# A change to a kernel

A Trainium2 kernel in raw Bass. Each change is traced through the code before it is run; then its result is given, and at the end why.

## The inputs

The reference program's inputs, by name, type and shape:

~~~text
x: float32 [6250, 256]
src: int32 [100000]
dst: int32 [100000]
edge_weight: float32 [100000]
L0_mix_Wqkv: float32 [768, 256]
L0_mix_bqkv: float32 [768]
L0_mix_Wproj: float32 [256, 256]
L0_mix_bproj: float32 [256]
L0_mix_temperature: float32 [1, 8, 1, 1]
L0_ffn_gate_w: float32 [256, 16]
L0_ffn_gate_b: float32 [16]
L0_ffn_w1: float32 [16, 256, 512]
L0_ffn_b1: float32 [16, 512]
L0_ffn_w2: float32 [16, 512, 256]
L0_ffn_b2: float32 [16, 256]
L0_ffn_gamma: float32 [256]
L0_ffn_beta: float32 [256]
~~~

## The kernel

This version passes the check below. Parts that the changes do not touch are left out, as marked.

~~~python
from contextlib import ExitStack
import concourse.bass as bass
from concourse import mybir
ALU = mybir.AluOpType
ACT = mybir.ActivationFunctionType
AX = mybir.AxisListType
F32 = mybir.dt.float32
I32 = mybir.dt.int32
BF16 = mybir.dt.bfloat16
U32 = mybir.dt.uint32
P = 128
N = 6250
E = 100000
C = 256
H, D = 8, 32
X = 16
F = 512
FC = F // P
NT = 50
NP = NT * P
EB = 8
GB = 12
NBK = 49
CT = 16
NCH = 49
ET = NCH * CT
assert ET * P >= E and NBK * P >= N
NB = 112
NRB = NB * EB // 64
assert NB * EB * P >= E + NBK * (2 * P - 1) and NRB * 64 == NB * EB
DUMMY = 1024 * P
CW = CT * P + P
WID = NBK * CT
TG = 112
NTG = WID // TG
assert TG * NTG == WID and TG % CT == 0
BEND = [7, 14, 21, 28, 35, 42, 47, 49]
OHA = 6
CAP = (ET + 4) * P
LW = DUMMY + NBK * CAP
BIG = 16384
DW = 48
NK = NBK
QB = 4
NQB = (NK + QB - 1) // QB
SKIP = 6
KE = 4
# ... lines 48 to 54 stand in the diff
U = 5
NU = NT // U
R = NP + P
ZW = C + 4
FT = 116
FTL = FT + 4
assert FT >= (2 * NP + X * (P - 1)) // P
ZR = X * R + 20 * P
def width(b):
    return min(QB, NK - QB * b)
def batch_of(c):
    return sum(c >= end for end in BEND)
def first_edge(z):
    if z >= 2 * NQB:
        return EP
    if z >= 2 * (NQB - 1):
        left = EP - KP - 2 * PER * (NQB - 1)
        return EP - left + (z % 2) * (left // 2)
    return KP + PER * z
def pair_order():
    order = [("edge", e) for e in range(KP)]
    for z in range(2 * NQB):
        mine = [("edge", e) for e in range(first_edge(z), first_edge(z + 1))]
        if z and z % 2 == 0:
            mine.insert(0, ("proj", QB * (z // 2 - 1)))
            mine.insert(2, ("proj", QB * (z // 2 - 1) + 2))
        order += mine
    order.append(("proj", NK - 1))
    return {what: i for i, what in enumerate(order)}
ORDER = pair_order()
PAIRS = len(ORDER)
def program(nc, x, srcT, dstT, wT, wqkvT, bqkv, wprojT, bproj, temp, gate_w, gate_b, w1, b1T, w2, b2,
            gamma, beta, out):
    with ExitStack() as ctx:
        def sb(name, shape, dt=F32):
            return ctx.enter_context(nc.sbuf_tensor(name, shape, dt))
        def sem(name):
            return ctx.enter_context(nc.semaphore(name))
        def sems(name, n):
# ... lines 94 to 101 left out
        bkt_dram = nc.dram_tensor("bkt_dram", [NRB, 64], I32).ap()
# ... lines 103 to 131 left out
        big = sb("big", [P, 2 * X * 1024])
        used = [0]
        def part(shape, dt=F32):
            n = 1
            for k in shape[1:]:
                n *= k
            a = big[:, used[0]:used[0] + n]
            used[0] += n
            if dt != F32:
                a = a.bitcast(dt)
            if len(shape) == 3:
                a = a.rearrange("p (a b) -> p a b", a=shape[1])
            if len(shape) == 4:
                a = a.rearrange("p (a b c) -> p a b c", a=shape[1], b=shape[2])
            return a
# ... lines 147 to 157 left out
        assert 15 * P <= 3 * NB * EB
        dstA = part([P, NB * EB], I32)
        locA = part([P, NB * EB])
        wA = part([P, NB * EB])
        iotaP = part([P, P])
        either = used[0]
        wqkv = part([P, 2, 3 * C])
        bqkv_b = part([P, 2 * C])
        scratch0 = used[0]
        qkvb = part([P, 2 * C])
        sq = part([P, 2 * C])
        ss = part([P, 2 * H])
        nrm = part([P, 2 * H])
        rn = part([P, 2 * H])
        kd = [part([P, H, DW]) for _ in range(2)]
        KX = 1 + 2 * P
        kx = [part([P, 2, KX]) for _ in range(2)]
        vb = [part([P, C]) for _ in range(2)]
        kk0 = part([P, H, 16, D])
        over = used[0]
        used[0] = either
        fin = [part([P, 512]) for _ in range(2)]
        ling = [part([P, 386]) for _ in range(2)]
        selT = part([P, 4, P])
        m2T = [part([P, 4, P]) for _ in range(2)]
        m16 = [part([P, P]) for _ in range(2)]
        linT = [part([P, P]) for _ in range(2)]
        gram = [part([P, P]) for _ in range(2)]
        gvec = [part([P, 1]) for _ in range(2)]
        cvec = [part([P, 1]) for _ in range(2)]
        qfree = used[0]
        used[0] = either
        dterm = part([P, 512])
        rden = part([P, 512])
        qT = [part([P, 512]) for _ in range(2)]
        assert used[0] <= either + 2308
        used[0] = qfree
        sqq = [part([P, 512]) for _ in range(2)]
        assert used[0] <= over - 4096
# ... lines 197 to 203 stand in the diff
        rows = big[:, ROW0:].rearrange("p (t c) -> p t c", t=NK)
        used[0] = late0
        rg = [part([P, P]) for _ in range(NRB)]
        assert used[0] <= ROW0
        win = [unsorted[:, P * k:P * (k + 1)] for k in range(14)]
        tailz = unsorted[:, 14 * P:15 * P]
        used[0] = scratch0
        wE = part([P, ET])
        bktB = part([P, ET // 2], BF16)
        packed = part([P, ET])
        iotaB = part([P, WID // 2], BF16).rearrange("p (b t) -> p b t", t=CT)
        Bm = [part([P, WID // 2], BF16).rearrange("p (b t) -> p b t", t=CT) for _ in range(2)]
        tri = part([P, WID // 2], BF16)
        bsel = part([P, NTG * NBK], BF16).rearrange("p (g m) -> p g m", g=NTG)
        onesB = part([P, P // 2], BF16)
        rankB = part([P, P // 2], BF16)
        ttS = [part([P, 4], BF16) for _ in range(2)]
        fold4 = part([P, 32])
        rawI = part([P, CT], I32)
        pkI = part([P, 2, CT], I32)
        pkF = [part([P, 2, CT]) for _ in range(2)]
        iotaC = part([P, CT])
        hit = part([P, CT, CT])
        lw = [part([P, CT, 2, CT]) for _ in range(2)]
        ohs0 = part([P, CT * P])
        ohs = [ohs0.rearrange("p (t s) -> p t s", t=CT), None]
        perm4 = [part([P, P]) for _ in range(2)]
        permC = [part([P, P]) for _ in range(2)]
        ntab = [part([P, 7, 2 * NBK]) for _ in range(2)]
        tab0 = used[0]
        cupI = part([P, 7, NBK], I32)
        ncolI = part([P, 7, NBK], I32)
        cend = part([P, 7, NBK])
        cbeg = part([P, 7, NBK])
        usel = part([P, 7, NBK])
        vsel = part([P, 7, NBK])
        msel = part([P, 7, NBK])
        reset = part([P, 7, NBK])
        brun = part([P, 8, NBK])
# ... lines 243 to 263 left out
        colj = part([P, NRB])
        rowj = part([P, NRB])
        row13 = part([P, NRB])
        bk13 = part([P, NRB])
        rpk = part([P, 2, 64], I32)
        assert used[0] <= ROW0, used[0]
        bk13I = sb("bk13I", [P, NRB], I32)
        idxr = sb("idxr", [P, NRB], I32)
# ... lines 272 to 274 left out
        sel13, sel13b = [ohs0[:, 1024 * m:1024 * m + NRB * NBK].rearrange("p (g b) -> p g b", g=NRB) for m in range(2)]
# ... lines 276 to 280 left out
        assert used[0] <= ROW0
# ... lines 282 to 300 left out
        tileB = late[0:1, 0:NB * EB].bitcast(I32)
# ... lines 302 to 349 left out
        ps_zT = [b6[:, 0:C], b7[:, 0:C]]
        ps_lg = [bank[0][:, 0:U * X], bank[3][:, 0:U * X]]
        ps_rk = bank[1][:, 0:U * X]
        ps_cnt = bank[2][:, 0:X]
        ps_hT = [bank[2], bank[3]]
        ps_y2 = [bqk[:, 0:C], bqk[:, 512:512 + C]]
        s_const = sem("s_const")
        s_cload = sem("s_cload")
        s_zz = sem("s_zz")
        s_rz = sem("s_rz")
        s_bp = sem("s_bp")
        s_bpe = sem("s_bpe")
        s_accb = sem("s_accb")
        s_B = sem("s_B")
        s_tt = sem("s_tt")
        s_ttS = sem("s_ttS")
        s_rank = sem("s_rank")
        s_tot = sem("s_tot")
        s_totS = sem("s_totS")
        s_pos = sem("s_pos")
        s_pk = sem("s_pk")
        s_oha0 = sem("s_oha0")
        s_oha = sem("s_oha")
        s_lw = sem("s_lw")
        s_perm = sem("s_perm")
        s_perm4 = sem("s_perm4")
        s_fold = sem("s_fold")
        s_foldS = sem("s_foldS")
        s_sort = sems("s_sort", 2)
        s_idxs = sem("s_idxs")
        s_win = sems("s_win", 7)
        s_scat = sem("s_scat")
        s_tailm = sem("s_tailm")
        s_idxt = sem("s_idxt")
        s_idxr = sem("s_idxr")
        s_rg = sems("s_rg", NRB // 2)
        s_rect = sem("s_rect")
        s_recs = sem("s_recs")
        s_bkt = sem("s_bkt")
# ... lines 389 to 394 stand in the diff
        s_act = sem("s_act")
        s_ask = sem("s_ask")
        s_xin = sems("s_xin", 2)
        s_xn = sem("s_xn")
        s_xnst = sem("s_xnst")
        s_d = sem("s_d")
        s_pair = sem("s_pair")
        s_gath = sems("s_gath", GB // 2)
        s_xTp = sem("s_xTp")
        s_xT = sem("s_xT")
        s_qkv = sem("s_qkv")
        s_bias = sem("s_bias")
        s_sq = sem("s_sq")
        s_kk = sem("s_kk")
        s_acc = sem("s_acc")
        s_mom = sem("s_mom")
        s_vb = sem("s_vb")
        s_qr = sem("s_qr")
        s_kx = sem("s_kx")
        s_kd = sem("s_kd")
        s_fin = sem("s_fin")
        s_finT = sem("s_finT")
        s_m2T = sem("s_m2T")
        s_corr = sem("s_corr")
        s_qT = sem("s_qT")
        s_qTc = sem("s_qTc")
        s_sel = sem("s_sel")
        s_feat = sem("s_feat")
        s_ym = sem("s_ym")
        s_R = sem("s_R")
        s_t = sem("s_t")
        s_den = sem("s_den")
        s_denr = sem("s_denr")
        s_o = sem("s_o")
        s_w = sem("s_w")
        s_gst = sem("s_gst")
        s_grt = sem("s_grt")
        s_gsc = sem("s_gsc")
        s_df = sem("s_df")
# ... lines 434 to 475 left out
        for what, i in ORDER:
# ... lines 477 to 479 left out
        def _(sp):
# ... lines 481 to 532 left out
            sp.dma_start(z_dram[X * R:, :].rearrange("(r p) c -> p r c", p=P),
                         padrow.unsqueeze(1).broadcast_to([P, 20, ZW])).then_inc(s_pz, 16)
# ... lines 535 to 579 left out
        def _(pool):
# ... lines 581 to 598 left out
            done(pool.iota(iotaP, [[1, P]], base=0, channel_multiplier=0, allow_small_or_imprecise_dtypes=True))
            done(pool.iota(iotaBf, [[1, NBK], [0, CT]], base=0, channel_multiplier=0, allow_small_or_imprecise_dtypes=True))
            done(pool.iota(pidx, [[0, 1]], base=0, channel_multiplier=1, allow_small_or_imprecise_dtypes=True))
            done(pool.iota(colj, [[64, NRB]], base=0, channel_multiplier=1, allow_small_or_imprecise_dtypes=True))
# ... lines 603 to 616 left out
            assert n[0] == NCONST
# ... lines 618 to 622 left out
            for m, end in enumerate(BEND):
# ... lines 624 to 632 left out
                if m == 0:
                    pool.wait_ge(s_bpe, 1)
                    pool.wait_ge(s_xn, NU)
                    for u in range(NU):
                        mine = acc[:, u * U:(u + 1) * U, :]
                        pool.tensor_tensor(mine, mine, bprojE.unsqueeze(1).broadcast_to([P, U, C]), ALU.add).then_inc(s_accb, 1)
# ... lines 639 to 655 left out
            for g in range(NRB):
# ... lines 657 to 659 left out
            pool.wait_ge(s_recs, NRB)
            pool.wait_ge(s_bktst, 16)
            pool.wait_ge(s_xnst, 16 * NU)
            for t in range(2 * EP):
                if t >= GB:
                    pool.wait_ge(s_pair, ORDER["edge", (t - GB) // 2] + 1)
# ... lines 666 to 688 left out
            for t in range(FT):
# ... lines 690 to 695 left out
                if 4 <= t < 4 + NT:
                    mine = acc[:, t - 4, :]
                    pool.tensor_tensor(mine, mine, beta_b[:], ALU.add).then_inc(s_xb, 1)
            pool.wait_ge(s_gb, 32)
            for u in range(NU):
                pool.wait_ge(s_fn, u + 1)
                pool.tensor_tensor(zc[u], zc[u], gamma_b.unsqueeze(1).broadcast_to([P, U, C]), ALU.mult).then_inc(s_gm, 1)
        @block.scalar
        def _(act):
# ... lines 705 to 720 left out
            def unit_root(u, q):
                answer(q, std5[:], mv[:, ds(u * U, U), 1:2].rearrange("p u o -> p (u o)"), ACT.Sqrt, bias=eps[:])
            def norm_rows(u):
                act.wait_ge(s_ask, 2 * u + 2)
                for j in range(min(U, NK - u * U)):
                    t = u * U + j
                    row = rows[:, ds(t, 1), :].rearrange("p o c -> p (o c)")
                    a = act.activation(row, acc[:, ds(t, 1), :].rearrange("p o c -> p (o c)"), ACT.Identity, scale=rstd[:, ds(t, 1)], bias=nbias[:, ds(t, 1)])
# ... lines 729 to 737 left out
                m = batch_of(c)
                act.wait_ge(s_tot, c + 1)
                if m >= 2:
                    act.wait_ge(s_idxs, m - 1)
                act.activation(ntab[m % 2][:, c - (BEND[m - 1] if m else 0), :], ps_tot, ACT.Copy).then_inc(s_totS, 1)
            def sort_perm(c):
                act.wait_ge(s_perm, c + 1)
                if c >= 2:
                    act.wait_ge(s_fold, c - 1)
                act.activation(perm4[c % 2], ps_perm, ACT.Copy).then_inc(s_perm4, 1)
            def sort_fold(c):
                act.wait_ge(s_fold, c + 1)
                if c >= 2:
                    act.wait_ge(s_sort[c % 2], 16 * (c // 2))
                act.activation(permC[c % 2][0:32, :], ps_fold, ACT.Copy).then_inc(s_foldS, 1)
            def sort_slots(c):
                act.wait_ge(s_pk, c + 1)
                if c >= 2:
                    act.wait_ge(s_perm, c - 1)
                for t in range(OHA):
                    act.activation(ohs[c % 2][:, t, :], iotaP, ACT.Square, scale=-1.0, bias=pkF[c % 2][:, 1, t:t + 1]
                                   ).then_inc(s_oha0, 1)
                act.wait_ge(s_oha0, OHA * (c + 1))
                mine = ohs[c % 2][:, 0:OHA, :]
                act.activation(mine, mine, ACT.Relu, scale=-1.0, bias=ones[:, 0:1]).then_inc(s_oha, 1)
            sort_totals(0)
            sort_table(0)
            for c in range(NCH):
                if c:
                    sort_perm(c - 1)
                if c < NCH - 1:
                    sort_totals(c + 1)
                sort_slots(c)
                if c < NCH - 1:
                    sort_table(c + 1)
                if c:
                    sort_fold(c - 1)
                if c < NU:
                    unit_root(c, 2 * c)
                if 0 < c <= NU:
# ... lines 778 to 788 stand in the diff
                act.activation(vb[k], bqk[:, 2 * C:3 * C], ACT.Copy).then_inc(s_vb, 1)
                act.activation(sq, qkvb, ACT.Square).then_inc(s_sq, 1)
# ... lines 791 to 802 stand in the diff
                act.wait_ge(s_qT, z + 1)
                if z >= 2:
                    act.wait_ge(s_ym, 16 * (z - 1))
                    act.wait_ge(s_t, z - 1)
                act.activation(qT[z % 2][:, 0:n], ps_X[:, 0:n], ACT.Copy)
# ... lines 808 to 814 stand in the diff
                        if m >= 8:
                            act.wait_ge(s_ym, m - 7)
                        act.activation(feat[g % 2][h][:, 0:n], bank[h][:, 0:n], ACT.Square).then_inc(s_feat, 1)
                    if g == 2 and z < 2 * NQB - 1:
                        turn_q(z + 1)
            turn_q(0)
            for z in range(2 * NQB):
                query_half(z)
            def gate_root(u):
                act.wait_ge(s_gst, u + 1)
                act.activation(std5[:], mv[:, u * U:(u + 1) * U, 1:2].rearrange("p u o -> p (u o)"), ACT.Sqrt, bias=eps[:]
                               ).then_inc(s_grt, 1)
            def gate_z(u):
                k = u % 2
                act.wait_ge(s_gsc, u + 1)
                if u >= 2:
                    act.wait_ge(s_zst[k], 16 * (u // 2))
                for j in range(U):
                    t = u * U + j
                    if u >= 2:
                        act.wait_ge(s_zsc[k][j], 32 * (u // 2))
                    act.activation(zt5[k][:, j, 0:C], acc[:, t, :], ACT.Identity, scale=rstd[:, t:t + 1], bias=nbias[:, t:t + 1]
                                   ).then_inc(s_z, 1)
            def gate_exp(u):
                act.wait_ge(s_df, u + 1)
                act.activation(ew[:], df[:], ACT.Exp).then_inc(s_ew, 1)
            def gate_turn(u):
                for j in range(U):
                    g = (U * (u % 2) + j) % 2
                    act.wait_ge(s_zTp, u * U + j + 1)
                    act.activation(zT[g], ps_zT[g].rearrange("p (c n) -> p c n", c=2), ACT.Copy).then_inc(s_zT, 1)
            for u in range(NU):
                gate_root(u)
                if u:
                    gate_exp(u - 1)
                gate_z(u)
                gate_turn(u)
            gate_exp(NU - 1)
            act.wait_ge(s_dz, 4)
            act.wait_ge(s_tab, 1)
            with act.Fori(X // 2, X) as e:
                row = act.value_load(tailI[0:1, ds(e, 1)], min_val=0, max_val=X * R - P)
                act.dma_start(z_dram[ds(row, P), :], padrow).then_inc(s_tail, 16)
            def evac_zT(t, k):
                act.wait_ge(f_zT, t + 1)
                act.activation(zT[k % 2], ps_zT[k % 2].rearrange("p (c n) -> p c n", c=2), ACT.Copy).then_inc(f_zTe, 1)
            def weigh(t, k):
                act.wait_ge(f_yo, t + 3)
                act.wait_ge(f_meta, t + 1)
                act.activation(yo[k], yo[k], ACT.Copy, scale=wslot[k][:]).then_inc(f_ys, 1)
            def expert(t, k):
                ex = act.value_load(expI[0:1, ds(t, 1)], min_val=0, max_val=X - 1)
                act.wait_ge(f_hT, t + 1)
                for c in range(FC):
                    a = act.activation(hT[k % 2][:, c, :], ps_hT[k % 2][:, c * P:(c + 1) * P], ACT.Relu,
                                       bias=b1c[:, ds(ex * FC + c, 1)])
# ... lines 871 to 884 left out
            def combine_root(u):
                act.wait_ge(s_cst, u + 1)
                act.activation(std5[:], mv[:, u * U:(u + 1) * U, 1:2].rearrange("p u o -> p (u o)"), ACT.Sqrt, bias=eps[:]
                               ).then_inc(s_crt, 1)
            def combine_rows(u):
                act.wait_ge(s_csc, u + 1)
                for j in range(U):
                    t = u * U + j
                    a = act.activation(zc[u][:, j, :], zc[u][:, j, :], ACT.Identity, scale=rstd[:, t:t + 1], bias=nbias[:, t:t + 1])
# ... lines 894 to 898 left out
        def _(v):
# ... lines 900 to 912 left out
            def loop(first, last, body):
                start = base[0] + n[0]
                per = body_steps[body]
                with v.Fori(first, last) as i:
                    base[0], n[0] = start + (i - first) * per, 0
                    body(i, False)
                    assert n[0] == per, n[0]
# ... lines 920 to 953 left out
            def count(c):
# ... lines 955 to 957 left out
                v.tensor_tensor(Bm[k], bktB[:, c * CT:(c + 1) * CT].unsqueeze(1).broadcast_to([P, NBK, CT]), iotaB,
                                ALU.is_equal).then_inc(s_B, 1)
# ... lines 960 to 1014 left out
            def sort_chunk(c):
# ... lines 1016 to 1031 left out
                at = mark(v.tensor_tensor(hit, iotaC.unsqueeze(1).broadcast_to([P, CT, CT]),
                                          pkF[k][:, 0, :].unsqueeze(2).broadcast_to([P, CT, CT]), ALU.is_equal))
                mark(v.tensor_tensor(ohs[k][:, OHA:CT, :], iotaP.unsqueeze(1).broadcast_to([P, CT - OHA, P]),
                                     pkF[k][:, 1, OHA:CT].unsqueeze(2).broadcast_to([P, CT - OHA, P]), ALU.is_equal))
                need(at)
                mark(v.tensor_tensor(lw[k][:, :, 0, :], hit, packed[:, sl].unsqueeze(2).broadcast_to([P, CT, CT]), ALU.mult))
                mark(v.tensor_tensor(lw[k][:, :, 1, :], hit, wE[:, sl].unsqueeze(2).broadcast_to([P, CT, CT]), ALU.mult))
# ... lines 1039 to 1045 left out
            def sort_setup():
# ... lines 1047 to 1062 left out
                mark(v.tensor_scalar(bsel[:, :, 0:NBK], bselI, p16, None, ALU.is_equal))
                mark(v.tensor_scalar(bsel[:, :, NBK:2 * NBK], bselI, p16, None, ALU.is_gt))
                mark(v.tensor_scalar(fold4, iotaP[:, 0:32], pm32, None, ALU.is_equal))
# ... lines 1066 to 1068 left out
                mark(v.tensor_scalar(brun[:, 0, :], iotaP[:, 0:NBK], float(CAP), float(DUMMY), ALU.mult, ALU.add))
                mark(v.tensor_scalar(bbase, iotaP[:, 0:NBK], float(CAP), float(DUMMY), ALU.mult, ALU.add))
# ... lines 1071 to 1073 left out
                mark(v.tensor_scalar(gbase, iotaP[:, 0:7], float(2 * CW), None, ALU.mult))
                mark(v.scalar_tensor_tensor(out=colj, in0=hi64.broadcast_to([P, NRB]), scalar=-64.0, in1=colj, op0=ALU.mult, op1=ALU.add))
                mark(v.tensor_scalar(wrapF, selR, float(D), -float(D), ALU.is_ge, ALU.mult))
                mark(v.tensor_scalar(selI, selI, pm32, None, ALU.is_equal))
# ... lines 1078 to 1081 left out
                mark(v.scalar_tensor_tensor(out=gbase, in0=hi64.broadcast_to([P, 7]), scalar=float(CW), in1=gbase, op0=ALU.mult, op1=ALU.add))
                mark(v.tensor_scalar(tailw, colp, float(NBK), float(P), ALU.is_ge, ALU.mult))
                mark(v.scalar_tensor_tensor(out=rowj, in0=hi64.broadcast_to([P, NRB]), scalar=float(LW // P), in1=colj, op0=ALU.mult, op1=ALU.add))
# ... lines 1085 to 1088 left out
                mark(v.tensor_scalar(wrapF, wrapF, pm32, None, ALU.is_equal))
                v.wait_ge(s_bp, 1)
                v.tensor_tensor(bprojE, bproj_b, ps_bp, ALU.add).then_inc(s_bpe, 1)
                join()
                mark(v.tensor_tensor(tailw, tailw, wordo, ALU.add))
                mark(v.tensor_tensor(sel.rearrange("p g f -> p (g f)"), wrapF.rearrange("p s i -> p (s i)"),
                                     selI.rearrange("p s i -> p (s i)"), ALU.add))
                join()
            def sort_finish():
                last = brun[:, BEND[-1] - BEND[-2], :]
                mark(v.scalar_tensor_tensor(out=jsel, in0=iotaP[:, 0:NBK], scalar=colp, in1=last, op0=ALU.is_equal, op1=ALU.mult, accum_out=off))
                link(v.tensor_tensor(fsel, last, bbase, ALU.subtract))
                link(v.tensor_tensor(idxt[:, 0:1], off, tailw, ALU.add))
                v.tensor_scalar(idxt[:, 1:2], idxt[:, 0:1], float(P), None, ALU.add).then_inc(s_idxt, 1)
                link(v.tensor_scalar(fcupI, fsel, 255.0, None, ALU.add))
                link(v.tensor_scalar(fncolI, fcupI, 8, None, ALU.arith_shift_right))
                link(v.tensor_scalar(fncolI, fncolI, 1, None, ALU.arith_shift_left))
                link(v.tensor_tensor_scan(fend, ones[:, 0:NBK], fncolI, 0.0, ALU.mult, ALU.add))
                link(v.tensor_tensor(fbeg, fend, fncolI, ALU.subtract))
                mark(v.scalar_tensor_tensor(out=fsel, in0=bbase, scalar=1.0 / P, in1=fbeg, op0=ALU.mult, op1=ALU.subtract))
                join()
                mark(v.tensor_scalar(fsel, fsel, -128.0, None, ALU.add))
                wide = [P, NRB, NBK]
                v.wait_ge(s_perm, NCH)
                mark(v.tensor_tensor(sel13, fend.unsqueeze(1).broadcast_to(wide), colj.unsqueeze(2).broadcast_to(wide), ALU.is_gt))
                mark(v.tensor_tensor(sel13b, fbeg.unsqueeze(1).broadcast_to(wide), colj.unsqueeze(2).broadcast_to(wide), ALU.is_gt))
                join()
                mark(v.tensor_reduce(bk13, sel13, AX.X, ALU.add))
                link(v.tensor_tensor(sel13b, sel13, sel13b, ALU.subtract))
                link(v.tensor_tensor(sel13b, sel13b, fsel.unsqueeze(1).broadcast_to(wide), ALU.mult))
                link(v.tensor_reduce(row13, sel13b, AX.X, ALU.add))
                v.tensor_tensor(idxr[:], row13, rowj, ALU.add).then_inc(s_idxr, 1)
                v.tensor_scalar(bk13I[:], bk13, -1.0, float(NBK), ALU.mult, ALU.add).then_inc(s_bkt, 1)
            def unpack():
                for g in range(NRB):
                    cols = slice(64 * g, 64 * (g + 1))
                    v.wait_ge(s_rect, g + 1)
                    mark(v.tensor_copy(wA[:, cols], ps_rec[g % 2][:, 64:P]))
                    link(v.tensor_copy(rpk[:, 0, :], ps_rec[g % 2][:, 0:64]))
                    mark(v.tensor_scalar(dstA[:, cols], rpk[:, 0, :], 7, None, ALU.arith_shift_right))
                    link(v.tensor_scalar(rpk[:, 1, :], rpk[:, 0, :], 127, None, ALU.bitwise_and))
# ... lines 1130 to 1142 stand in the diff
                mine = flat(acc[:, ds(bk, 1), :])
                v.wait_ge(s_pair, p + 1)
                v.wait_ge(s_add, ADDS[p])
                v.tensor_tensor(mine, mine, ps_pair[p % 2][:, 0:C], ALU.add).then_inc(s_add, 1)
            def collect_proj(i):
                p = ORDER["proj", i]
                v.wait_ge(s_pair, p + 1)
# ... lines 1150 to 1161 stand in the diff
                                       window(kd[k], h * DW + 1, [[1, 16], [1, D]]), ALU.mult)
            def key_turn(s):
                k = s % 2
                e = KE * (s - SKIP)
                def edges(a, b):
                    if s >= SKIP:
                        for i in range(a, b):
                            edge(e + i)
                v.wait_ge(s_qkv, s + 1)
                if s:
                    v.wait_ge(s_kk, s)
# ... lines 1173 to 1179 stand in the diff
                v.sem_inc(s_ask, 1)
                if s >= SKIP:
                    collect_edge(2 * e)
                v.wait_ge(s_act, NU + s + 1)
                link(v.tensor_scalar(nrm, nrm, EPS_N, None, ALU.max))
                link(v.reciprocal(rn, nrm))
                link(v.tensor_tensor(rn, rn, fac, ALU.mult))
                if s == NK - 1:
                    link(v.tensor_scalar(rn[:, H:2 * H], rn[:, H:2 * H], vmask, None, ALU.mult))
                qh = qkvb[:, 0:C].rearrange("p (h d) -> p h d", h=H)
                kh = qkvb[:, C:2 * C].rearrange("p (h d) -> p h d", h=H)
                rq = rn[:, 0:H].unsqueeze(2)
                rk_ = rn[:, H:2 * H].unsqueeze(2)
                if s >= 2:
                    v.wait_ge(s_acc, s - 1)
                    v.wait_ge(s_kx, s - 1)
                mark(v.tensor_tensor(kd[k][:, :, 0:D], kh, rk_.broadcast_to([P, H, D]), ALU.mult))
                mark(v.tensor_tensor(kd[k][:, :, D:DW], kh[:, :, 0:16], rk_.broadcast_to([P, H, 16]), ALU.mult))
                if s == 0:
                    v.wait_ge(s_xnst, 16 * NU)
                v.tensor_tensor(qrow(s).rearrange("p (h d) -> p h d", h=H), qh, rq.broadcast_to([P, H, D]), ALU.mult
                                ).then_inc(s_qr, 1)
                join()
                v.sem_inc(s_kd, 1)
                for h in range(3):
                    shifted(k, h)
                edges(1, 2)
                for h in range(3, 6):
                    shifted(k, h)
                edges(2, 3)
                shifted(k, 6)
                shifted(k, 7).then_inc(s_kk, 1)
                edges(3, KE)
            def finish_moments():
                v.wait_ge(s_acc, NK)
                for a in range(2):
                    mark(v.tensor_scalar(fin[a], bank[a][:], 0.5, None, ALU.mult))
                    mark(v.tensor_copy(ling[a], bank[2 + a][:, 0:386]))
                join()
# ... lines 1219 to 1246 left out
            def query_half(z):
                b, a = z // 2, z % 2
                n = P * width(b)
                mine = [e for what, e in ORDER if what == "edge" and first_edge(z) <= e < first_edge(z + 1)]
                go = iter(mine)
                def next_edge():
                    e = next(go, None)
                    if e is not None:
                        edge(e)
# ... lines 1256 to 1276 left out
                for e in go:
                    edge(e)
# ... lines 1279 to 1291 left out
            def gate_back(u):
                k = u % 2
                v.wait_ge(s_lg, u + 1)
                link(v.tensor_tensor(lg[:], ps_lg[k].rearrange("p (u e) -> p u e", u=U),
                                     gb_b[:].unsqueeze(1).broadcast_to([P, U, X]), ALU.add))
# ... lines 1297 to 1306 left out
                for m in range(2):
                    mark(v.tensor_tensor(oh[m], iota16[:].unsqueeze(1).broadcast_to([P, U, X]),
                                         idf[:, :, m:m + 1].broadcast_to([P, U, X]), ALU.is_equal))
# ... lines 1310 to 1323 left out
                link(v.tensor_scalar(wsum[:], ew[:], 1.0, None, ALU.add))
                link(v.reciprocal(wsum[:], wsum[:]))
                link(v.tensor_tensor(wlow[:], ew[:], wsum[:], ALU.mult))
                mark(v.tensor_tensor(zt5[k][:, :, C + 2], wsum[:], wlow[:], ALU.subtract))
                mark(v.tensor_copy(zt5[k][:, :, C + 3], wlow[:]))
                v.wait_ge(s_rk, u + 1)
                mark(v.tensor_tensor(crun[:], crun[:], csum[:], ALU.add))
                link(v.tensor_tensor(rk, ps_rk.rearrange("p (u e) -> p u e", u=U),
                                     base16[:].unsqueeze(1).broadcast_to([P, U, X]), ALU.add))
                for m in range(2):
                    link(v.tensor_tensor(pk, rk, oh[m], ALU.mult))
                    link(v.tensor_reduce(posf[:, :, m:m + 1], pk, AX.X, ALU.add))
                v.tensor_copy(idxz[k][:], posf[:]).then_inc(s_idxz, 1)
            def combine_front(u):
                v.wait_ge(s_zl[u // 2], 64)
                link(v.tensor_tensor(zc[u], zc[u], z1[u], ALU.add))
                row_stats(lambda j: zc[u][:, j, :], mv[:, u * U:(u + 1) * U, :])
                v.sem_inc(s_cst, 1)
            def combine_out(u):
                v.wait_ge(s_gm, u + 1)
                v.tensor_tensor(zc[u], zc[u], acc[:, u * U:(u + 1) * U, :], ALU.add).then_inc(s_fo, 1)
            body_steps = {}
            v.wait_ge(s_cload, NCLOAD)
            v.wait_ge(s_const, NCONST)
            mark(v.tensor_scalar(fac[:, 0:H], temp_b, SCALE * SCALE, None, ALU.mult))
            mark(v.memset(fac[:, H:2 * H], SCALE))
            mark(v.memset(ssc[:, 0:H], SCALE * SCALE))
            mark(v.memset(ssc[:, H:2 * H], 1.0))
            mark(v.memset(crun[:], 0.0))
            join()
            sort_setup()
            for c in range(NCH):
                sort_chunk(c)
            sort_finish()
            v.wait_ge(s_zz, 16 * (NU + 2))
            v.wait_ge(s_accb, NU)
            for k in range(2):
                link(v.memset(kx[k][:, :, 0:1], 1.0))
            for s in range(SKIP):
# ... lines 1363 to 1370 stand in the diff
            for z in range(2 * NQB):
                query_half(z)
            collect_proj(NK - 1)
            v.wait_ge(s_add, ADDS[PAIRS])
            gate_front(0)
            scales(0, s_grt, s_gsc)
            for u in range(NU):
                if u < NU - 1:
                    gate_front(u + 1)
                gate_back(u)
            join()
            v.sem_inc(s_cc, 1)
            v.wait_ge(s_cnt, 1)
            v.wait_ge(s_dz, 4)
            link(v.tensor_copy(cntR[:], ps_cnt))
            link(v.tensor_tensor(tailI[:], cntR[0:1, :], base16[0:1, :], ALU.add))
            v.sem_inc(s_tab, 1)
            link(v.tensor_tensor(cmpc, cntR[:].unsqueeze(2).broadcast_to([P, X, NT]),
                                 thr.unsqueeze(1).broadcast_to([P, X, NT]), ALU.is_gt))
            link(v.tensor_reduce(ntl, cmpc, AX.X, ALU.add))
            link(v.tensor_tensor_scan(endt, ones[:, 0:X], ntl, 0.0, ALU.mult, ALU.add))
            link(v.tensor_tensor(cmpt, endt.unsqueeze(1).broadcast_to([P, FTL, X]),
                                 tau.unsqueeze(2).broadcast_to([P, FTL, X]), ALU.is_le))
            link(v.tensor_reduce(etau, cmpt, AX.X, ALU.add))
            link(v.tensor_tensor(cmpt[0:1], cmpt[0:1], ntl[0:1, :].unsqueeze(1).broadcast_to([1, FTL, X]), ALU.mult))
            link(v.tensor_reduce(stau, cmpt[0:1], AX.X, ALU.add))
            link(v.tensor_tensor(stau, tau[0:1, :], stau, ALU.subtract))
            mark(v.tensor_scalar(expI, etau[0:1, :], float(X - 1), None, ALU.min))
            link(v.tensor_scalar(eregR, etau[0:1, :], float(R), None, ALU.mult))
            link(v.scalar_tensor_tensor(out=rowI, in0=stau, scalar=float(P), in1=eregR, op0=ALU.mult, op1=ALU.add))
            v.sem_inc(s_tab, 1)
            def copy_w(t, k, first=False):
                ex = v.value_load(expI[0:1, ds(t, 1)], min_val=0, max_val=X - 1)
                if not first:
                    v.wait_ge(f_hT, t - 1)
                v.tensor_copy(w1c[k % 2], w1s[:, ds(ex, 1), :, :].rearrange("p o c f -> p (o c) f")).then_inc(f_w, 1)
            def meta(t, k, i):
                v.wait_ge(s_ztin[k % 2], 32 * i + 16 * (k // 2 + 1))
                k, i = k % 4, i + k // 4
# ... lines 1410 to 1412 left out
                link(v.scalar_tensor_tensor(out=wmask[:], in0=zt[k % 2][:, C + 1:C + 2], scalar=etau[:, ds(t, 1)],
                                            in1=zt[k % 2][:, C + 2:C + 3], op0=ALU.is_equal, op1=ALU.mult))
# ... lines 1415 to 1447 left out
        def _(pe):
# ... lines 1449 to 1458 left out
            def rank(c):
# ... lines 1460 to 1466 left out
                for g in range(NTG):
                    held = ttS[k][0:TG, g:g + 1].broadcast_to([TG, P])
# ... lines 1469 to 1475 left out
                for g in range(NTG):
                    a = pe.matmul(ps_tot, ttS[k][0:TG, g:g + 1].broadcast_to([TG, P]), bsel[0:TG, g, :], start=(g == 0),
# ... lines 1478 to 1480 left out
                k = c % 2
                pe.wait_ge(s_lw, c + 1)
                pe.wait_ge(s_oha, c + 1)
                if c:
                    pe.wait_ge(s_perm4, c)
                for t in range(CT):
                    a = pe.matmul(ps_perm[32 * (t % 4):32 * (t % 4 + 1), :], lw[k][:, t].rearrange("p w c -> p (w c)"),
                                  ohs[k][:, t, :], start=(t < 4), stop=(t >= CT - 4), skip_group_check=True)
                a.then_inc(s_perm, 1)
            def fold(c):
                pe.wait_ge(s_perm4, c + 1)
                if c:
                    pe.wait_ge(s_foldS, c)
                pe.matmul(ps_fold, fold4, perm4[c % 2], start=True, stop=True).then_inc(s_fold, 1)
            for c in range(2):
                a = pe.matmul(ps_bp, bvT[:, c:c + 1].broadcast_to([P, P]), wproj[:, c, :], start=(c == 0), stop=(c == 1))
            a.then_inc(s_bp, 1)
            pe.wait_ge(s_bpe, 1)
            totals(0)
            rank(0)
            for c in range(NCH):
                if c < NCH - 1:
                    totals(c + 1)
                    rank(c + 1)
                if c:
                    fold(c - 1)
                permute(c)
            fold(NCH - 1)
            def turn_records():
                for g in range(NRB):
                    pe.wait_ge(s_rg[g // 2], 32)
                    if g >= 2:
                        pe.wait_ge(s_recs, g - 1)
                    pe.transpose(ps_rec[g % 2], rg[g], ident[:]).then_inc(s_rect, 1)
            def open_pair(p):
                if p >= 2:
                    pe.wait_ge(s_add, ADDS[p - 1])
            def edge(e):
                p = ORDER["edge", e]
# ... lines 1520 to 1526 stand in the diff
                a.then_inc(s_pair, 1)
            def proj(i):
                p = ORDER["proj", i]
                b = i // QB
                pe.wait_ge(s_o, 2 * b + 2)
                open_pair(p)
                for j in range(min(2, NK - i)):
                    cols = slice(P * (i + j - QB * b), P * (i + j - QB * b + 1))
                    for c in range(2):
                        a = pe.matmul(ps_pair[p % 2][:, C * j:C * (j + 1)], oT[b % 2][c][:, cols], wproj[:, c, :],
                                      start=(c == 0), stop=(c == 1))
                a.then_inc(s_pair, 1)
            def moments(s, part_):
                k = s % 2
                if part_ == 0:
                    pe.wait_ge(s_kk, s + 1)
                    pe.wait_ge(s_vb, s + 1)
                    pe.wait_ge(s_kx, s + 1)
                if part_ < 2:
                    for j in range(4):
                        h = 4 * part_ + j
                        pe.matmul(bank[part_][D * j:D * (j + 1), :], vb[k][:, D * h:D * (h + 1)],
                                  kk[k][:, h].rearrange("p s i -> p (s i)"), start=(s == 0), stop=(s == NK - 1),
                                  skip_group_check=True)
                else:
                    for c in range(2):
                        pe.matmul(bank[2 + c][:, 0:KX], vb[k][:, P * c:P * (c + 1)], kx[k][:, c, :], start=(s == 0), stop=False,
                                  skip_group_check=True)
                        a = pe.matmul(bank[2 + c][:, KX:KX + 1 + P], kx[k][:, c, 1:1 + P], kx[k][:, c, 0:1 + P], start=False,
                                      stop=(s == NK - 1), skip_group_check=True)
                    a.then_inc(s_acc, 1)
            def turn_xn(s):
                if s:
                    pe.wait_ge(s_bias, s + 1)
                for c in range(2):
                    a = pe.transpose(ps_xT[:, c * P:(c + 1) * P], rows[:, s, c * P:(c + 1) * P], ident[:])
                a.then_inc(s_xTp, 1)
            def project_in(s):
                pe.wait_ge(s_xT, s + 1)
# ... lines 1566 to 1571 left out
            def key_turn(s):
                def edges(a, b):
                    if s >= SKIP:
                        for i in range(a, b):
                            edge(KE * (s - SKIP) + i)
# ... lines 1577 to 1594 left out
            for s in range(SKIP):
                key_turn(s)
            turn_records()
            for s in range(SKIP, NK):
# ... lines 1599 to 1644 left out
            def query_half(z):
                b, c = z // 2, z % 2
                n = P * width(b)
                go = iter(range(first_edge(z), first_edge(z + 1)))
                def next_edge():
                    e = next(go, None)
                    if e is not None:
                        edge(e)
# ... lines 1653 to 1677 left out
                for e in go:
                    edge(e)
# ... lines 1680 to 1701 left out
            def rank(u):
                pe.wait_ge(s_cc, u + 1)
                pe.matmul(ps_rk, upper[:], cc.rearrange("p u e -> p (u e)"), start=True, stop=False, skip_group_check=True)
                pe.matmul(ps_rk.rearrange("p (u e) -> p u e", u=U), ones[:], crun[:].unsqueeze(1).broadcast_to([P, U, X]),
                          start=False, stop=False, skip_group_check=True)
                for j in range(U - 1):
                    later = U - 1 - j
                    a = pe.matmul(ps_rk[:, (j + 1) * X:U * X].rearrange("p (u e) -> p u e", u=later), ones[:],
                                  cc[:, j:j + 1, :].broadcast_to([P, later, X]), start=False, stop=(j == U - 2),
# ... lines 1711 to 1751 left out
def kernel(x, src, dst, edge_weight, L0_mix_Wqkv, L0_mix_bqkv, L0_mix_Wproj, L0_mix_bproj, L0_mix_temperature,
# ... lines 1753 to 1756 left out
    def edges(a, fill=0):
        a = np.asarray(a)
        full = np.full((ET * P,), fill, a.dtype)
        full[:E] = a
# ... lines 1761 to 1779 left out
~~~

## The check

Each version is built for the chip and then run in the instruction-level simulator with its race detector on. The run must end, and the outputs must be finite and agree with the reference within bounds. A version can fail by a data race, a semaphore race, a deadlock, NaN or inf, wrong values, a read of memory that it has not written, or a refusal by the build. The simulator fills memory that was never written with NaN and refuses most reads of bytes that still belong to an earlier tile.

## Change 1, to the kernel above

~~~diff
--- before.py
+++ after.py
@@ -48,7 +48,7 @@
 KP = (NK - SKIP) * KE
 EP = 440
 PER = 11
-assert 2 * EP <= NB * EB and 2 * EP * P >= E + NBK * (2 * P - 1)
+assert PER <= 15 and EP % 2 == 0 and 2 * EP <= NB * EB and 2 * EP * P >= E + NBK * (2 * P - 1)
 SCALE = float(D) ** 0.25
 EPS_N = 1e-12
 EPS_LN = 1e-5
@@ -197,7 +197,8 @@
         used[0] = over
         oT0 = [part([P, 512]) for _ in range(2)]
         late0 = used[0]
-        wd = [part([P, P]) for _ in range(2 * EB)]
+        wdA = part([P, 2 * EB, P])
+        wd = [wdA[:, k, :] for k in range(2 * EB)]
         gx = [part([P, C]) for k in range(GB)]
         ROW0 = 2 * X * 1024 - NK * C
         assert used[0] <= ROW0, used[0]
@@ -389,6 +390,7 @@
         s_bktst = sem("s_bktst")
         s_bktld = sem("s_bktld")
         s_add = sem("s_add")
+        s_off = sem("s_off")
         s_etab = sem("s_etab")
         s_zero = sem("s_zero")
         s_dve = sem("s_dve")
@@ -778,11 +780,20 @@
                     norm_rows(c - 1)
             sort_perm(NCH - 1)
             sort_fold(NCH - 1)
+            def offsets(q):
+                if 4 * q < 2 * EP:
+                    if 4 * q >= 2 * EB:
+                        act.wait_ge(s_pair, ORDER["edge", 2 * q - EB + 1] + 1)
+                    act.wait_ge(s_recs, 4 * q // 64 + 1)
+                    for t in range(4 * q, 4 * q + 4):
+                        act.activation(wd[t % (2 * EB)], iotaP, ACT.Square, scale=-1.0, bias=locA[:, t:t + 1]).then_inc(s_off, 1)
             def evac_xT(s, k):
                 act.wait_ge(s_xTp, s + 1)
                 act.activation(xT[k], ps_xT.rearrange("p (c n) -> p c n", c=2), ACT.Copy).then_inc(s_xT, 1)
             def key_turn(s):
                 k = s % 2
+                if s >= SKIP:
+                    offsets(2 * (s - SKIP) + 2)
                 act.wait_ge(s_bias, s + 2)
                 if s >= 2:
                     act.wait_ge(s_acc, s - 1)
@@ -791,12 +802,17 @@
                 answer(NORM_ASKS + s, nrm, ss, ACT.Sqrt)
                 if s < NK - 1:
                     evac_xT(s + 1, 1 - k)
+                if s >= SKIP:
+                    offsets(2 * (s - SKIP) + 3)
                 act.wait_ge(s_kd, s + 1)
                 kh = kd[k][:, :, 0:D].rearrange("p (a h) d -> p a h d", a=2)
                 act.activation(kx[k][:, :, 1:1 + P].rearrange("p a (h d) -> p a h d", h=4), kh, ACT.Copy)
                 act.activation(kx[k][:, :, 1 + P:KX].rearrange("p a (h d) -> p a h d", h=4), kh, ACT.Square).then_inc(s_kx, 1)
             evac_xT(0, 0)
             for s in range(NK):
+                if s == SKIP:
+                    offsets(0)
+                    offsets(1)
                 key_turn(s)
             def turn_q(z):
                 n = P * width(z // 2)
@@ -808,7 +824,10 @@
                 act.activation(sqq[z % 2][:, 0:n], ps_X[:, 0:n], ACT.Square).then_inc(s_qTc, 1)
             def query_half(z):
                 n = P * width(z // 2)
+                mine = [e // 2 + 2 for e in range(first_edge(z), first_edge(z + 1)) if e % 2 == 0]
                 for g in range(4):
+                    for q in mine[2 * g:2 * g + 2]:
+                        offsets(q)
                     for h in range(4):
                         m = 16 * z + 4 * g + h
                         act.wait_ge(s_sel, m + 1)
@@ -1130,13 +1149,13 @@
                     v.tensor_copy(locA[:, cols], rpk[:, 1, :]).then_inc(s_recs, 1)
             def qrow(t):
                 return flat(rows[:, ds(t, 1), :])
-            def weight(t):
-                if t >= 2 * EB:
-                    v.wait_ge(s_pair, ORDER["edge", (t - 2 * EB) // 2] + 1)
-                if t % 64 == 0:
-                    v.wait_ge(s_recs, t // 64 + 1)
-                v.tensor_scalar(wd[t % (2 * EB)], iotaP, locA[:, t:t + 1], wA[:, t:t + 1], ALU.is_equal, ALU.mult
-                                ).then_inc(s_d, 1)
+            def weights(q):
+                if 4 * q < 2 * EP:
+                    mine = wdA[:, 4 * q % (2 * EB):4 * q % (2 * EB) + 4, :]
+                    v.wait_ge(s_off, 4 * (q + 1))
+                    v.scalar_tensor_tensor(out=mine, in0=mine, scalar=0.0,
+                                           in1=wA[:, 4 * q:4 * q + 4].unsqueeze(2).broadcast_to([P, 4, P]),
+                                           op0=ALU.is_equal, op1=ALU.mult).then_inc(s_d, 1)
             def collect_edge(t):
                 p = ORDER["edge", t // 2]
                 bk = v.value_load(tileB[0:1, t:t + 1], min_val=0, max_val=NT - 1)
@@ -1150,12 +1169,9 @@
                 for j in range(min(2, NK - i)):
                     v.wait_ge(s_add, ADDS[p] + j)
                     v.tensor_tensor(tile(i + j), tile(i + j), ps_pair[p % 2][:, C * j:C * (j + 1)], ALU.add).then_inc(s_add, 1)
-            def weights(e):
-                for t in (2 * e + EB, 2 * e + EB + 1):
-                    if t < 2 * EP:
-                        weight(t)
             def edge(e):
-                weights(e)
+                if e % 2 == 0:
+                    weights(e // 2 + 2)
                 collect_edge(2 * e)
             def shifted(k, h):
                 return v.tensor_tensor(kk[k][:, h], window(kd[k], h * DW, [[0, 16], [1, D]]),
@@ -1173,7 +1189,7 @@
                     v.wait_ge(s_sq, s)
                 v.tensor_tensor(qkvb, bqk[:, 0:2 * C], bqkv_b, ALU.add).then_inc(s_bias, 1)
                 if s >= SKIP:
-                    weights(e)
+                    weights(e // 2 + 2)
                 v.wait_ge(s_sq, s + 1)
                 link(v.tensor_reduce(ss, sq.rearrange("p (g d) -> p g d", d=D), AX.X, ALU.add))
                 link(v.scalar_tensor_tensor(out=ss, in0=ss, scalar=1e-30, in1=ssc, op0=ALU.max, op1=ALU.mult))
@@ -1363,8 +1379,8 @@
                 key_turn(s)
             unpack()
             v.wait_ge(s_bktld, 16)
-            for t in range(EB):
-                weight(t)
+            weights(0)
+            weights(1)
             for s in range(SKIP, NK):
                 key_turn(s)
             finish_moments()
@@ -1520,7 +1536,8 @@
                 open_pair(p)
                 for j in range(2):
                     t = 2 * e + j
-                    pe.wait_ge(s_d, t + 1)
+                    if e % 2 == 0 and j == 0:
+                        pe.wait_ge(s_d, e // 2 + 1)
                     if j == 0:
                         pe.wait_ge(s_gath[e % (GB // 2)], 32 * (e // (GB // 2) + 1))
                     a = pe.matmul(ps_pair[p % 2][:, 0:C], wd[t % (2 * EB)], gx[t % GB], start=(j == 0), stop=(j == 1))
~~~

### Trace

1. Hunks in order.
 - Constants: the assert gains `PER <= 15 and EP % 2 == 0`; with PER = 11 and EP = 440 both hold.
 - Buffers: sixteen separate `wd` parts become one `wdA = part([P, 2 * EB, P])`, with `wd[k]` a view of it.
 - Semaphores: `s_off` is new, incremented by the Scalar engine.
 - Scalar engine: `offsets(q)` writes four `wd` tiles with (loc − iota)². It is called at s == SKIP (q = 0, 1), twice per key turn from SKIP on, and inside `query_half`.
 - Vector engine: `weight(t)` becomes `weights(q)`, one in-place op over four tiles, with one `s_d` increment per q instead of per tile.
 - The prologue `for t in range(EB): weight(t)` becomes `weights(0)`, `weights(1)`.
 - PE: `edge(e)` waits `s_d >= e // 2 + 1` on even e only.

2. Shape and arithmetic. `wdA` has 16·128 = 2048 columns, the same total as before, so `gx` and the ROW0 assert do not move. For t with locA = 5, Square(−iota + 5) is 0 exactly at iota = 5 and a positive integer elsewhere. `is_equal 0.0` then `mult` by wA gives the old value. `in0` is [P, 4, 128] and `in1` is [P, 4] broadcast to the same shape, both fp32 in SBUF. The bias `locA[:, t:t+1]` is a [P, 1] fp32 operand, which ScalarE takes. Each element is read and written at one place with equal patterns, so the in-place form holds.

3. PE wait counts. Edge 0 uses tiles 0 and 1 and waits `s_d >= 1`, which is q = 0. Edge 1 uses tiles 2 and 3, also q = 0, covered by the wait at edge 0 on the same in-order queue. Edge 100 waits 51, which is q = 50, tiles 200 to 203. Edge 438 waits 220; q runs 0..219 because 4q < 880. The counts match.

4. Slot reuse from q = 4 on. `act.wait_ge(s_pair, ORDER["edge", 2 * q - EB + 1] + 1)` for q = 4 names edge 1, which read tiles 2 and 3. Slots 0..3 were read by edges 0 and 1, so the later of the two is named. For q = 10 the edge is 13, reading tiles 26 and 27; slots 8..11 held tiles 24..27. The Vector engine's earlier write of those slots is behind PE's `s_d` wait and so behind `s_pair`. That closes for q >= 4.

5. Removed waits. The old `weight` had the Vector engine wait on `s_recs`; that went. Is wA read too early? `unpack` marks the wA copy, links the next operations, and increments `s_recs` on the locA copy. `offsets` waits `s_recs >= 4q//64 + 1` and only then raises `s_off`, on which the Vector engine waits for 4(q + 1). wA for q = 16 (columns 64..67) needs `s_recs >= 2`; the wait gives 2. The path passes through the Scalar engine and is ordered.

6. The first write of `wd` has moved to another engine. Who owned those bytes before? The lines read `late0 = used[0]`, then `wdA = part(...)`, and after the `rows` view `used[0] = late0` and `rg = [part([P, P]) for _ in range(NRB)]`. Both begin at `late0` with 128 columns per tile, so `wd[k]` and `rg[k]` are the same bytes for k = 0..13.

7. The users of `rg` are the gathers behind `s_rg` and PE's `turn_records`: for each g, wait `s_rg[g // 2]`, wait `s_recs >= g - 1` when g >= 2, then `pe.transpose(ps_rec[g % 2], rg[g], ...)`. Before the change the first write of `wd` was on the Vector queue after `unpack()`, whose loop executes `v.wait_ge(s_rect, g + 1)` up to 14. All fourteen transposes had therefore finished.

8. After the change `offsets(0)` has 4q = 0 < 16, so no `s_pair` wait; its only wait is `s_recs >= 1`. Does any earlier Scalar instruction imply the end of `turn_records`? The Scalar queue has just issued key_turn(5), whose visible waits are `s_bias` 7, `s_acc` 4, `s_xTp` 7 and `s_kd` 6. The Vector engine raises `s_kd` 6 in key_turn(5), before `unpack`. PE's turns 0 to 5 are issued before `turn_records`. None of these names the end of the transposes.

9. Run by hand. The Vector engine unpacks g = 0 and `s_recs` becomes 1. PE's transpose of rg[2] waits for exactly `s_recs >= 1`, and rg[3] for 2, rg[4] for 3, rg[7] for 6. At `s_recs` = 1 the Scalar engine is free to write wd[0], wd[1], wd[2], wd[3] and, through `offsets(1)`, wd[4] to wd[7]. Its wait is again 0·64 + 1 = 1, as 4q//64 = 0.

10. Can anything delay the write to wd[7] until rg[7] has been read? That transpose needs `s_recs` 6, while the Scalar chain needs 1. Five more Vector unpacks, each several linked ops, stand between them. `offsets(2)` in key_turn(6) stands before `act.wait_ge(s_bias, 8)`, so it too writes wd[8..11] over rg[8..11] with only `s_recs >= 1`. Some gathers may also still be landing; only the waits `s_rg` on PE order them. `s_rect` is nowhere awaited in `offsets`. Nothing orders the Scalar writes against PE's reads of rg[2..11], and on likely timing the records would also be overwritten.

11. Key-phase liveness, briefly. At s, e = 4(s − 6); `offsets(e/2 + 2)` needs edge e − 3 and `offsets(e/2 + 3)` needs edge e − 1, both edges of the previous turn on PE, so no cycle shows there. In `query_half` the PE interleaving is left out; any trouble there would come later than step 9.

12. Forecast: the weight pipeline itself is consistent, but its Scalar writes into `wd` start after the first record block while `rg`, on the same bytes, still has blocks to transpose. The missing order is structural, so the race detector should stop at those SBUF bytes before wrong numbers reach an output.

Verdict before the run: it fails with a data race (chance of passing: 4 in 100).

### Result

The version failed with a data race.

~~~text
RaceCondition: Single-core race (core 0)
WRITE(big) without proper synchronization with prior op READ(big) which is PE instruction #2311, but this WRITE is only synchronized with PE instructions through #2310.
Prior Instruction I-27129 :  PE Matmult wait:S[s_rg0]>=32 out=[dt.float32@b67_set+512:[[1024, 128], [1, 128]]] in=[dt.float32@ident_set:[[128, 128], [1, 128]], dt.float32@big_set+15199:[[32768, 128], [1, 128]]] start_tensor_calc=True stop_tensor_calc=True is_transpose=True tile_size=(128, 128) tile_position=(0, 0)  update:S[s_rect]++1
Current Instruction I-6869 : ACT Activation out=[dt.float32@big_set+15199:[[32768, 128], [1, 128]]] in=[dt.float32@big_set+4395:[[32768, 128], [1, 128]], dt.float32@big_set+2604:[[32768, 128], [1, 1]], -1, 0] func=ActivationFunctionType.Square  update:S[s_off]++1
~~~

## Trying a fix

Steps 8 to 10 found it. Both operands at `big_set+15199` are `rg[1]` and `wd[1]`: bias 2604 is locA column 1, since iotaP, 4395, lies 1792 above locA. Thus `s_recs` 1 covers PE #2310 (`rg[0]`), not #2311. Scalar must await all NRB transposes through `s_rect`.

~~~diff
--- before.py
+++ after.py
@@ -812,4 +812,5 @@
             for s in range(NK):
                 if s == SKIP:
+                    act.wait_ge(s_rect, NRB)
                     offsets(0)
                     offsets(1)
~~~

`s_rect` reaches 14 only after every `rg` block has been landed and read, so all later `wd` writes on the Scalar queue are ordered. `turn_records` and `unpack` follow turn 5 and show no need of a later Scalar instruction, so no cycle appears. No space or count changes. The remaining risk is in `query_half`: for odd first edges, `offsets` at g = 0 needs that half's first pair, and the PE interleaving is left out. Chance of passing: 80 in 100.

The patched version deadlocked.

~~~text
DeadlockException: Deadlock detected!
simulate(): machine quiescent with 21 timeline(s) still parked — deadlock:
  Core 0: PE waits for ACT, ACT waits for PE.
  The program has branches, so an instruction said to be still to come may never run.
  Core 0: PE is stuck at I-29079 (Matmult, kernel.py:1647): s_feat (Sem186) is 8 and must be >= 9. ACT I-7920 (Activation, kernel.py:837) would add 1, but comes 11 instructions after I-7907, where ACT is stuck; 407 more instructions would add to it.
  Core 0: ACT is stuck at I-7907 (EventSemaphore, just before kernel.py:789): s_pair (Sem160) is 177 and must be >= 178. PE I-29089 (Matmult, kernel.py:1544) would add 1, but comes 6 instructions after I-29079, where PE is stuck; 287 more instructions would add to it.
[cut]
~~~

### A second try, on top of the first

The race is gone; a deadlock that it hid now shows. In Scalar's `query_half(0)`, `s_feat` 8 puts Scalar at g = 2. The even edges are 172 to 182, so `mine[4:6]` begins with q = 92, whose reuse wait names edge 2·92 − 7 = 177, hence `s_pair` 178. PE has finished 177 pairs, through edge 176, and issues edge 177 only after the matmul that needs `s_feat` 9, which Scalar raises after `offsets(92)`. The line `for q in mine[2 * g:2 * g + 2]` asks for four edges per g, faster than PE issues them. Moving everything to the end would starve Vector's `weights` and with it `s_add`. A repair can spread the calls: one more per g, the remainder after the last feature. Even and odd halves start on different edge parity, so only even halves take two at g = 0.

~~~diff
--- before.py
+++ after.py
@@ -828,5 +828,5 @@
                 mine = [e // 2 + 2 for e in range(first_edge(z), first_edge(z + 1)) if e % 2 == 0]
                 for g in range(4):
-                    for q in mine[2 * g:2 * g + 2]:
+                    for q in mine[g + 1 - z % 2 if g else 0:g + 2 - z % 2]:
                         offsets(q)
                     for h in range(4):
@@ -838,4 +838,6 @@
                     if g == 2 and z < 2 * NQB - 1:
                         turn_q(z + 1)
+                for q in mine[5 - z % 2:]:
+                    offsets(q)
             turn_q(0)
             for z in range(2 * NQB):
~~~

In even halves the groups g = 1, 2, 3 now wait for the half's edges 1, 3, 5, counted from 0; in odd halves for 0, 2, 4. The first run shows edge 3 issued before the fifth feature and edge 5 after the matmul needing the ninth. The slices cover each q once, in order, so the `s_off` counts stay. The risk is the left-out interleaving in later halves with projections, and Vector waiting longer for `s_off`. Chance of passing: 73 in 100.

The patched version passed the check.

The run confirms that both faults are gone; no chip ran it. The patch cures them and gives up Scalar's start after the first block of `unpack()`. "Scalar must await ... through `s_rect`" is too narrow: `s_recs` at NRB also follows all transposes. "Even and odd halves start on different edge parity" fails for the last two, 436 and 438, harmlessly. Pacing after half 0 and "would starve" are guesses at left-out lines. `PER <= 15` is now stale.

## Why change 1 failed

Tiles carved at the same offset are the same bytes, so a write to the new tile must follow every read and write of the old one. The race message applies that rule, and the Trainium skill's big-picture page agrees that engines run unsynchronized and that unsynced access to one memory is a real hazard. Before change 1 the Vector engine ran the whole of `unpack()`, with its `s_rect` waits, ahead of its own first `wd` write. After change 1 nothing orders the writes over `rg[1]` to `rg[11]` behind their transposes, so a chip could transpose overwritten records (not run).

The second rule is for liveness: a wait on an in-order queue must not name work that the other queue issues only after something still behind that wait. Before change 1 `weight` held the reuse wait on the Vector queue, and the printed lines of Scalar's `query_half` had no wait on a pair, so features could go on while edges lagged. The patched slices ask for fewer edges ahead of each group of features after the first, and leave the last `offsets` until all features of the half are issued.

The trace in hindsight. The forecast was right. Step 6 (shared bytes) with steps 8 and 9 (`s_recs >= 1`) decided it. Step 10 is short by one block: "PE's reads of rg[2..11]" should be `rg[1]` to `rg[11]`. The transpose of `rg[1]` has no `s_recs` wait, since that applies only for g >= 2, and it is the pair reported. Step 10's overwriting by "likely timing" is a guess. Step 11 left the `query_half` interleaving open and said that trouble there would come later; the first try's run found a deadlock exactly there. Its claim for the key phase agrees with the patched version, which passed.

To carry over. When the first write of a buffer moves to another engine, look for other names carved at the same offset, and check that the new engine's wait covers every read and write of the old tiles and not only the first block. Then check each wait that moved with it: the work it names must not need anything that the new engine issues later.
